# A change to a kernel

A Trainium2 kernel in Tile. Each change is traced through the code before it is run; then its result is given, and at the end why.

## The inputs

The reference program's inputs, by name, type and shape:

~~~text
x: float32 [8, 512, 32, 32]
L0_conv_gn_w: float32 [512]
L0_conv_gn_b: float32 [512]
L0_conv_qkv_w: float32 [1536, 512]
L0_conv_qkv_b: float32 [1536]
L0_conv_proj_w: float32 [512, 512]
L0_conv_proj_b: float32 [512]
L1_conv_gn_w: float32 [512]
L1_conv_gn_b: float32 [512]
L1_conv_wq: float32 [512, 512]
L1_conv_bq: float32 [512]
L1_conv_wk: float32 [512, 512]
L1_conv_bk: float32 [512]
L1_conv_wv: float32 [512, 512]
L1_conv_bv: float32 [512]
L1_conv_wp: float32 [512, 512]
L1_conv_bp: float32 [512]
~~~

## The kernel

This version passes the check below. Parts that the changes do not touch are left out, as marked.

~~~python
import math
from contextlib import ExitStack
import concourse.bass as bass
import concourse.tile as tile
from concourse import bass_isa, mybir
from concourse._compat import with_exitstack
from concourse.masks import make_identity
F32 = mybir.dt.float32
F32R = mybir.dt.float32r
BF = mybir.dt.bfloat16
F16 = mybir.dt.float16
I32 = mybir.dt.int32
# ... lines 13 to 15 left out
P = 128
B, C, HH, WW = 8, 512, 32, 32
T = HH * WW
CC = C // P
NT = T // P
NH = T // 512
# ... lines 22 to 36 left out
V_GN0W, V_GN0B, V_PB0, V_GN1W, V_GN1B, V_BQ, V_BK, V_BP, V_BV, V_QKB = range(0, 40, 4)
V_HB = V_QKB + 2 * PAIRS
V_N = V_HB + HEADS
WP0, WQ1, WK1, WV1, WP1, NQ1, NK1, NV1 = range(8)
# ... lines 41 to 50 left out
):
    nc = tc.nc
    PSUM = bass.MemoryType.PSUM
    class InOrder:
# ... lines 55 to 74 left out
        def do(self, cost, work, ready=None):
            if InOrder.planned:
                ready = pe.t + 0.25 if ready is None else ready
                self.fill(ready)
                self.t = max(self.t, ready) + cost
            work()
            return self.t
        def later(self, name, cost, work, ready=0.0, within=30.0):
            if InOrder.planned:
                self.chores.append((name, cost, work, max(ready, pe.t), pe.t + within))
            else:
                work()
# ... lines 87 to 109 left out
        def settle(self, what):
            while True:
                i = next((i for i, c in enumerate(self.chores) if c[0] == what), None)
                if i is None:
                    return
                self.begin(i)
    dve, act, pe = InOrder(nc.vector), InOrder(nc.scalar), InOrder(nc.tensor)
    def elements(n):
        return 0.21 + n * 0.957e-3
    def chore():
        dve.fill(pe.t)
    def awaits(t):
        pe.t = max(pe.t, t + 0.1)
    x_v = x.rearrange("b (cc p) h w -> b p cc (h w)", p=P)
    out_v = out.rearrange("b (cc p) h w -> b p cc (h w)", p=P)
    const = ctx.enter_context(tc.tile_pool(name="const", bufs=1))
    small = ctx.enter_context(tc.tile_pool(name="small", bufs=4))
    dram = ctx.enter_context(tc.tile_pool(name="dram", bufs=1, space=bass.MemoryType.DRAM))
    vec = const.tile([P, V_N], F32, name="vec")
# ... lines 129 to 142 left out
    with tc.tile_pool(name="band", bufs=1) as band:
# ... lines 144 to 162 left out
    def stat_tiles(n, nm):
        return (
            small.tile([P, n, NH, 6], F32, tag=f"gst{n}", name=f"gst_{nm}"),
            small.tile([P, n, 2], F32, tag=f"gmv{n}", name=f"gmv_{nm}"),
        )
    def aggregate(mv, st, i):
        dve.bn_aggr(mv[:, i, :], st[:, i, :, :].rearrange("p a s -> p (a s)"))
    def norm_steps(
        src, dst, wcol, bank, nm, ccs=range(CC), fine=False, put=None, mv=None, apply=None
    ):
        n, c0 = len(ccs), ccs[0]
        put = put or (lambda hf, cost, work: work())
        if mv is None:
            st, mv = stat_tiles(n, nm)
# ... lines 177 to 183 left out
        ps = bank(f"gps_{nm}")[:, 0:n]
        mm(ps, lhsT=gavg, rhs=mv[:, :, 0], start=True, stop=True)
# ... lines 186 to 209 left out
        for hf in range(NH):
# ... lines 211 to 220 left out
        for _ in norm_steps(src, dst, wcol, bank, nm):
# ... lines 222 to 234 left out
    with ExitStack() as fast:
        wts = fast.enter_context(tc.tile_pool(name="wts", bufs=1))
        def pair_ps(name):
            return ps_s.tile([P, 2, 512], F32, tag="s", name=name)
        def av_bank(name):
            return ps_v.tile([P, 512], F32, tag="v", name=name)
        def score_bank(name):
            return pair_ps(name)[:, 0, :]
        def bank(name):
# ... lines 244 to 247 left out
        raw_p = fast.enter_context(tc.tile_pool(name="raw", bufs=2))
        l1p = fast.enter_context(tc.tile_pool(name="l1p", bufs=1))
        wm_d = [dram.tile([P, 2, CC // 2, C // 2], F32, tag=f"wm{n}", name=f"wm_d{n}") for n in range(4)]
        x1_d = [[[dram.tile([P, 2, 512], F32, tag=f"x1_{b}_{r}_{hf}", name=f"x1_d{b}_{r}_{hf}")
# ... lines 252 to 255 left out
        cut, at = {}, 0
# ... lines 257 to 291 left out
        with tc.tile_pool(name="p1w", bufs=1) as p1w, tc.tile_pool(
            name="p1", bufs=2
        ) as p1, tc.tile_pool(name="ps_1", bufs=8, space=PSUM) as ps_1:
# ... lines 295 to 298 left out
            col = {n: 0 for n in ("qmax", "kmax", "vmax", "qmin", "kmin", "vmin")}
# ... lines 300 to 317 left out
            def split_weights(raw, g, cs):
# ... lines 319 to 321 left out
                def second():
                    dve.tensor_tensor(low, raw, high.bitcast(F32), ALU.subtract)
                    dve.scalar_tensor_tensor(
                        mix, low.bitcast(F32), -SH, high.bitcast(F32), ALU.mult, ALU.add
                    )
# ... lines 327 to 363 left out
            u_ring = l1p.tile([P, 2, 512], F32, tag="rs", name="u_ring")
# ... lines 365 to 372 left out
            def three(nm, left, right):
                a, m = (one(f"{nm}_{i}") for i in range(2))
                pairs = [(left[i][cc], right[i][cc]) for i in range(2) for cc in range(CC)]
# ... lines 376 to 428 left out
            stage = [raw_p.tile([P, T], F32, tag="raw", name=f"stage_{i}") for i in range(2)]
# ... lines 430 to 432 left out
            gbb = l1p.tile([P, CC, 32], F32, tag="acc1", name="gbb")
# ... lines 434 to 437 left out
            def bias(i):
# ... lines 439 to 480 left out
            def spread0(c):
                d, mean, var, root, rstd, step, off = cols0(c)
# ... lines 483 to 509 left out
            def keep(outs, isk, hf):
# ... lines 511 to 529 left out
            second = []
# ... lines 531 to 616 left out
                    t = raw_p.tile([P, T], F32, tag="raw", name=f"rest_{i}").rearrange(
                        "p (c n) -> p c n", c=CC
                    )
# ... lines 620 to 655 left out
            for b in range(B):
                for hf in range(NH):
                    if hf == 0:
                        ahead = norm(b + 1, None if b else mv1) if b + 1 < B else iter(())
                        if b == 0:
                            side = [chores(), after(4, ahead)]
                        else:
                            side = [one_by_one(split_half(b, 1)), every_second(ahead)]
# ... lines 664 to 667 left out
                    else:
# ... lines 669 to 674 left out
                        side = [ahead]
                    n = 0
                    for _ in blocks(b, hf):
# ... lines 678 to 680 left out
                        if hf == 1 and b + 1 < B and n == (4 if b else 1):
                            for _ in ahead:
                                pass
                            side = [one_by_one(split_half(b + 1, 0))]
# ... lines 685 to 712 left out
        qkp = fast.enter_context(tc.tile_pool(name="qkp", bufs=2))
        ptp = fast.enter_context(tc.tile_pool(name="ptp", bufs=4))
        partp = fast.enter_context(tc.tile_pool(name="partp", bufs=6))
        aop = fast.enter_context(tc.tile_pool(name="aop", bufs=5))
        l2p = fast.enter_context(tc.tile_pool(name="l2p", bufs=1))
# ... lines 718 to 725 left out
        QUAD = P // 4
# ... lines 727 to 762 left out
        def settle(what):
            while True:
                i = next((i for i, (_, name, _) in enumerate(dealt) if name == what), None)
                if i is None:
                    break
                dealt.pop(i)[2]()
            dve.settle(what)
        ao = {}
        CAST_BY_DMA, CAST_BY_DVE, BY_DMA, HELD = (0, 1, 4), (6,), PAIRS * NH * NT + 10, CC + 2
        def load_pair(b, j, u=None):
# ... lines 773 to 776 left out
                    raw = aop.tile([P, NH, 512], F32, tag="ao", name="raw_first").rearrange(
                        "p h n -> p (h n)"
                    )
                else:
                    raw = raw_p.tile([P, T], F32, tag="raw", name=f"raw_{nm}_{i}")
# ... lines 782 to 785 left out
            def whole(raw, _, i):
# ... lines 787 to 791 left out
            vt = qkp.tile([P, NT, P], F16, tag="v", name=f"v_{nm}")
            todo = (qt, kt, vt.rearrange("p t d -> p (t d)"))
            if b == 0:
                vfs[j] = xp.tile([P, 2, 256], F32, tag="x", name=f"vf_{nm}")[:, :, 0:P]
            def quants(i):
                for n, step in enumerate((quant, quant2, *([whole] if i == 2 and b == 0 else []))):
                    name, work = "qk" if i < 2 else "qv", lambda step=step: step(raws[i], todo[i], i)
                    if u is None or InOrder.planned:
                        dve.later(name, 0.7, work, pe.t + 12.0, 45.0)
                    else:
                        at = u + (7, 9, 15)[i] + n + (8 if b and j else 0)
                        dealt.append((at, name, work))
                        if (i, n) == (0, 1):
                            dealt.append((at, "qk", fetch_v))
# ... lines 806 to 813 left out
            if u is None or InOrder.planned:
                dve.later("qk", 0.0, fetch_v)
            return qt, kt, vt
        spare = l1p.tile([P, 7, CC // 2, 256], F32, tag="g", name="spare")
        def attention():
            units = [(b, j, hf, s) for b in range(B) for j in range(PAIRS) for hf in range(NH)
                     for s in range(NT)]
            pairs = {}
            pairs[0, 0] = load_pair(0, 0)
            pts, parts, avs, sms, rss, ready, put_off = {}, {}, {}, {}, {}, {}, {}
            st_free, at_hand = [0.0, 0.0], set()
            aside = l2p.tile([P, 3, NT // 2, 256], F32, tag="vsum", name="aside")
            def scores(u):
                b, j, hf, s = units[u]
                if hf == 0 and s == 0:
                    settle("qk")
                nm = f"{b}_{j}_{hf}"
                qt, kt, _ = pairs[b, j]
                st = pair_ps(f"st_{nm}_{s}")
                if (u < 8 or u % 4 == 1) and fold_left[0] > HELD:
                    fold_step()
                awaits(st_free[-2])
                for i, r in enumerate(HALF):
                    mm(
                        st[:, i, :], lhsT=kt[r, bass.ts(s, P)],
# ... lines 839 to 844 left out
                elif u < BY_DMA and s in CAST_BY_DMA:
                    at = (u // NT * len(CAST_BY_DMA) + CAST_BY_DMA.index(s)) % 3
                    pt = spare[:, 1 + 2 * at : 3 + 2 * at].rearrange("p i k n -> p i (k n)")
                else:
                    pt = ptp.tile([P, 2, 512], F32, tag="p", name=f"pt_{nm}_{s}")
                there = act.do(
                    1.12, lambda: act.activation(pt, st, AF.Exp, scale=esc),
                    max(pe.t + 0.25, ready.get(u - 4, 0.0) + 0.1),
                )
                st_free.append(there)
                pts[u] = pt, there
            def split(u):
                b, j, hf, s = units[u]
                pt, there = pts.pop(u)
                if not InOrder.planned:
                    for v in [v for v in put_off if v < u - 2]:
                        put_off.pop(v)()
                    deal(u)
                else:
                    for v in list(put_off):
                        at_hand.add(v)
                        dve.later("sum", elements(1024), put_off.pop(v), pe.t, 9.0)
                if plain(b, s):
                    parts[u], ready[u] = pt, there
# ... lines 869 to 871 left out
                def rest():
                    dve.tensor_tensor(two[:, 1], pt, two[:, 0], ALU.subtract)
# ... lines 874 to 878 left out
                def cast(copy=act.copy):
                    at_hand.add(u)
                    copy(two[:, 0], pt)
                    done_at = act.t if copy == act.copy else there + 1.5
                    dve.later("sum", elements(1024), rest, done_at + 0.1, 9.0)
# ... lines 884 to 889 left out
                else:
                    act.later("cast", 1.02, cast, there, 7.0)
            def need(u):
                if u in put_off:
                    put_off.pop(u)()
                while u not in ready:
                    e, name = (act, "cast") if u not in at_hand else (dve, "sum")
                    e.begin(next(i for i, c in enumerate(e.chores) if c[0] == name))
            def over_keys(us):
                need(us[-1])
                awaits(ready[us[-1]])
                pe.t += 0.12
                for u in us:
# ... lines 903 to 905 left out
                    if plain(b, s):
                        for i in range(4):
                            r = slice(i * QUAD, (i + 1) * QUAD)
# ... lines 909 to 913 left out
                    for w in range(2):
                        for i in range(4):
                            r = slice(i * QUAD, (i + 1) * QUAD)
                            mm(
                                avs[b, j, hf][r, :], lhsT=pairs[b, j][2][:, s, r],
# ... lines 919 to 921 left out
            def totals(us):
                pe.t += 0.12
                for u in us:
# ... lines 925 to 929 left out
                    for n in range(4):
                        row = sms[b, j, hf][n * QUAD : (n + 1) * QUAD, :]
                        if plain(b, s):
                            mm(row, lhsT=ones[:, 0:QUAD], rhs=parts[u - 4 + n // 2 * 4][:, n % 2, :],
                               start=False, stop=True)
                        else:
                            mm(row, lhsT=ones16, rhs=parts[u][:, n // 2, n % 2, :], start=(s == 0),
                               stop=(s == NT - 1))
                    for v in (u - 4, u) if plain(b, s) else (u,):
                        del parts[v]
            def finish(b, j, hf, u):
                nm = f"{b}_{j}"
                if hf == 0:
                    if b:
                        settle("ao")
                    ao[b, j] = aop.tile([P, NH, 512], F32, tag="ao", name=f"ao_{nm}")
                    if b == 0 and j % 2 == 1:
                        rss[b, j] = kept_u[:, 0:2].rearrange("p h k n -> p h (k n)")
                    else:
                        rss[b, j] = l1p.tile([P, NH, 512], F32, tag="rs", name=f"rs_{nm}")
                aot, rs = ao[b, j], rss[b, j]
                act.do(0.6, lambda: act.copy(aot[:, hf, :], avs.pop((b, j, hf))))
                act.do(0.6, lambda: act.copy(rs[:, hf, :], sms.pop((b, j, hf))))
                if hf == 0:
                    return
                del rss[b, j]
                n = b * PAIRS + j
                apart = small.tile([P, 2, 16], F32, tag="apart", name=f"apart_{nm}")
                for w in range(2):
                    nc.sync.dma_start(
                        apart[:, w, :],
                        rs[2 * w * QUAD : 2 * (w + 1) * QUAD : QUAD].rearrange(
                            "r h (p k) -> r h p k", k=16
                        ),
# ... lines 964 to 969 stand in the diff
                    dve.reciprocal(r, r)
                    nc.sync.dma_start(rs_d[n].rearrange("r (p k) -> (r p) k", k=16), r)
                    for i, r in enumerate(HALF):
                        nc.sync.dma_start(
                            rs[r], rs_d[n][2 * i : 2 * i + 2, :].partition_broadcast(CH)
                        )
                    if InOrder.planned:
                        dve.later("ao", elements(1100), divide, dve.t + 7.0, 20.0)
                    else:
                        dealt.append((u + (20 if j < PAIRS - 1 else 13), "ao", divide))
                if InOrder.planned:
                    dve.later("ao", 0.4, spread, pe.t + 5.0, 8.0)
                else:
                    dealt.append((u + (12 if j < PAIRS - 1 else 7), "ao", spread))
            for u in (0, 2, 4):
                for i in (u, u + 1):
                    scores(i)
                    split(i)
                yield 0
            for u in range(0, len(units), 4):
                b, j, hf, s = units[u]
                if hf == 0 and s == 0:
                    n = b * PAIRS + j + 1
                    if n < B * PAIRS:
                        pairs[divmod(n, PAIRS)] = load_pair(*divmod(n, PAIRS), u)
                    settle("qv")
# ... lines 996 to 1008 left out
                    two(split, u + 6)
                    two(scores, u + 8)
                elif dense:
                    over_keys((u, u + 1))
                    totals((u, u + 1))
                    two(split, u + 6)
                    two(scores, u + 8)
                    over_keys((u + 2, u + 3))
                    totals((u + 2, u + 3))
                else:
                    over_keys(range(u, u + 4))
                    totals(range(u, u + 4))
                    two(split, u + 6)
                    two(scores, u + 8)
                if s == NT - 4:
                    finish(b, j, hf, u)
                two(split, u + 8)
                pe.t += 0.15
                last = (j, hf, s) == (PAIRS - 1, NH - 1, NT - 4)
                yield b + last
        xts, sums, wms, wps, mvs = {}, {}, {}, {}, {}
        def load_x2(b, dma):
            xts[b] = l1p.tile([P, CC, T], F32, tag="h", name=f"h2_{b}")
# ... lines 1032 to 1039 stand in the diff
            pieces = [(wps[0][:, cc, :], w_sq[WP0][:, cc, :]) for cc in range(CC)] + [
                (xts[0][:, cc, bass.ts(hf, 512)], x_v[0, :, cc, bass.ts(hf, 512)])
                for hf in range(NH) for cc in range(CC)
            ]
            for n, (dst, src) in enumerate(pieces):
                dealt.append((u + 3 * n, "load", lambda dst=dst, src=src: tc.add_manual_dep(
                    nc.sync.dma_start(dst, src).ins, dve.last.name, IN_ORDER, reason="order"
                )))
        def wm_tiles(b):
            two = [
                ptp1.tile([P, 4, CC // 2, C // 2], F32, tag="p1", name=f"wm_{b}_{n}")
                for n in range(2)
            ]
            wms[b] = [t[:, i : i + 2] for t in two for i in (0, 2)]
            return wms[b]
# ... lines 1055 to 1062 stand in the diff
                for oc in range(CC):
                    ps = bank(f"pj_{b}_{hf}_{oc}")
                    for cc in range(CC):
                        mm(
                            ps, lhsT=wp0[:, cc, bass.ts(oc, P)], rhs=ao[b, cc][:, hf, :],
                            start=(cc == 0), stop=(cc == CC - 1),
                        )
                    xx = xts[b][:, oc, bass.ts(hf, 512)]
                    def evict():
                        dve.scalar_tensor_tensor(
                            xx, ps, vec[:, V_PB0 + oc : V_PB0 + oc + 1], xx, ALU.add, ALU.add
                        )
                        nc.sync.dma_start(x1_d[b][oc // 2][hf][:, oc % 2, :], xx)
                    def stats(oc=oc, hf=hf, xx=xx):
                        dve.bn_stats(st[:, oc, hf, :], xx)
                        if hf == NH - 1:
                            aggregate(mvs[b], st, oc)
                    dve.do(elements(550), evict)
                    dve.later("pj", 0.62 + 0.2 * hf, stats, within=4.0)
                    chore()
                if hf + 1 < NH:
                    yield -1
            settle("pj")
            for k in [k for k in ao if k[0] == b]:
                del ao[k]
        K0, K1 = slice(0, CC // 2), slice(CC // 2, CC)
        tt = dve.tensor_tensor
        def quarters(b, hf):
            return [
                xts[b][:, k, hf * 512 + i * 256 : hf * 512 + (i + 1) * 256]
                for k in (K0, K1) for i in range(2)
            ]
        def norm1(b, bank=bank):
            def at(cc, hf):
                return xts[b][:, cc, bass.ts(hf, 512)]
            def put(hf, cost, work):
                if hf == 0:
                    dve.do(cost, work)
                else:
                    dve.later("h", cost, work, within=27.0)
            def put_sum(hf, i, work):
                if hf == 0:
                    dve.later("t4" if i == 3 else "t", elements(512), work, within=10.0 + 2.0 * i)
                else:
                    put(hf, elements(512), work)
            for n, _ in enumerate(norm_steps(
# ... lines 1109 to 1114 stand in the diff
                    for hf in range(NH):
                        h11, h12, h21, h22 = quarters(b, hf)
                        t1, t2, t4 = (sums[b][:, i, hf] for i in range(3))
                        for i, args in enumerate((
                            (t1, h12, h11), (t2, h22, t1), (h12, h22, h12), (t4, h21, t2)
                        )):
                            put_sum(hf, i, lambda args=args: tt(*args, ALU.subtract))
                yield
        def inverse1(b, hf, acc):
            nm = f"l1_{b}_{hf}"
            sm = row_sums([acc[:, bass.ts(i, P)] for i in range(4)], score_bank, nm)
            rs = l1p.tile([P, 512], F32, tag="rs1", name=f"rs1_{b}_{hf}")
            n = b * NH + hf
            rest = inverse(sm, rs[:, 0:P], NR0 + n * 4, rs1_d[n], nm)
            def spread():
                rest()
                nc.sync.dma_start(
                    rs, rs1_d[n].rearrange("(o r) n -> o (r n)", o=1).partition_broadcast(P)
# ... lines 1133 to 1141 stand in the diff
                k = left.shape[1]
# ... lines 1143 to 1149 stand in the diff
            work = (
                (0, x, True, keep, 0), (1, y, True, add, 0), (2, x, False, keep, 1),
                (3, y, True, keep, 2), (4, x, False, add, 2), (6, y, False, add, 1),
# ... lines 1153 to 1163 stand in the diff
        def a_block(b, hf, gq, u):
            h11, h3, h21, h22 = quarters(b, hf)
            t1, t2, t4 = (sums[b][:, i, hf] for i in range(3))
            a11, a12, s3, a22, s1, s2, s4 = (wa[:, i] for i in range(7))
            g11, g12, g21, g22, v1, v2, v4 = slots(gq)
            def biased(dst, ps, row):
                for t in range(2):
                    e = 2 * row + t
                    there = act.do(0.42, lambda: act.activation(
                        dst[:, t, :], ps[:, t, :], AF.Identity, bias=gb[:, e : e + 1]
                    ))
                return there
            def keep(n, ps):
                return biased(u[n], ps, min(n, 1))
            for step in seven(
                f"g_{b}_{hf}",
                ((a11, h11), (a12, h21), (s2, t2), (s3, h3), (s1, t1), (s4, h22), (a22, t4)),
                keep, lambda ps: biased(g12, ps, 0),
                lambda n, ps: dve.do(
                    elements(512), lambda: tt((g11, g21, g22)[n], ps, u[n], ALU.add)
                ),
            ):
                if hf == 0 and step == 3 and b > 0:
                    load_wm(b)
                if hf == 0 and step in (2, 5):
                    settle("t" if step == 2 else "t4")
                if step == 7:
                    for args in (
                        (v1, g11, g12, ALU.subtract), (g12, g22, g12, ALU.add),
                        (v2, g22, v1, ALU.subtract), (v4, g21, v2, ALU.subtract),
                    ):
                        if hf == 0:
                            dve.later("g", elements(512), lambda args=args: tt(*args))
                        else:
                            dve.do(elements(512), lambda: tt(*args))
                yield step
        def from_tokens(nm, b, n, rights, whole, add):
            h11, h3, h21, h22 = quarters(b, n)
            t1, t2, t4 = (sums[b][:, i, n] for i in range(3))
# ... lines 1203 to 1208 left out
            return seven(
                nm,
                ((h11, r11), (h21, r21), (t2, v2), (t1, v3), (h3, v1), (t4, r22), (h22, v4)),
                lambda n, ps: act.do(0.59, lambda: act.copy(u[n], ps)),
                whole,
                lambda n, ps: add(n, ps, u[n]),
                av_bank if spare else bank,
            )
        def v_block2(b, n, vt):
# ... lines 1218 to 1220 left out
            def part(row, col):
                m = n * NT // 2 + 2 * row
                return vt[:, m : m + 2, col * 256 : (col + 1) * 256]
            return from_tokens(
                f"v2ps_{b}_{n}", b, n, (w11, w21, w22, v1, v2, v3, v4),
                lambda ps: act.do(0.59, lambda: act.copy(part(0, 1), ps)),
                lambda i, ps, u: dve.do(
                    elements(512), lambda: tt(part(*((0, 0), (1, 0), (1, 1))[i]), ps, u, ALU.add)
                ),
            )
        def s_block(b, hf, n, gq, pts, gather):
            g11, v3, g21, g22, v1, v2, v4 = slots(gq)
            pts[n] = ptp1.tile([P, NT // 2, 512], F32, tag="p1", name=f"p2_{b}_{hf}_{n}")
            def part(row, col):
                return pts[n][:, 2 * row : 2 * row + 2, col * 256 : (col + 1) * 256]
            def exp(dst, src, ready=None):
                return act.do(
                    0.62, lambda: act.activation(dst, src, AF.Exp, scale=SM1), ready
                )
            def add(i, ps, u):
                dst = part(*((0, 0), (1, 0), (1, 1))[i])
                there = dve.do(elements(512), lambda: tt(dst, ps, u, ALU.add))
                exp(dst, dst, there + 0.1)
                if i == 1:
                    gather(pts[n], 1)
                return there
            def whole(ps):
                there = exp(part(0, 1), ps)
                gather(pts[n], 0)
                return there
            return from_tokens(
                f"s2_{b}_{hf}_{n}", b, n, (g11, g21, g22, v1, v2, v3, v4), whole, add
            )
        def o_run(b, hf, vt, vs, ps_, pts, acc, rx, between):
            a11, s3, a12, a22 = (
                vt[:, m * NT // 2 : (m + 1) * NT // 2, r * 256 : (r + 1) * 256]
                for m, r in ((0, 0), (0, 1), (1, 0), (1, 1))
            )
            s1, s2, s4 = (vs[:, i] for i in range(3))
# ... lines 1260 to 1262 left out
            t1, t2, t4 = ps_
            nm = f"o2_{b}_{hf}"
            u = [kept_u[:, i] for i in range(3)]
            rs = None
            at = ((0, 0), (1, 0), (1, 1))
            def add(n, ps):
                return dve.do(elements(512), lambda: tt(u[n], ps, u[n], ALU.add))
            def scale(c, col):
                w = rs[:, col * 256 : (col + 1) * 256].rearrange("p (o n) -> p o n", o=1)
                tt(*([c] + list(bass.broadcast_tensor_aps(c, w))), ALU.mult)
            def put(row, col, c):
                r = rx[row, col]
                for t in range(2):
                    e = 2 * row + t
# ... lines 1277 to 1279 left out
                c0 = hf * 512 + col * 256
                nc.sync.dma_start(out_v[b, :, 2 * row : 2 * row + 2, c0 : c0 + 256], r)
            def whole(ps):
                settle("o")
                settle("o0")
                w = rs[:, 256:512].rearrange("p (o n) -> p o n", o=1)
                there = dve.do(elements(512), lambda: tt(
                    *([u[0]] + list(bass.broadcast_tensor_aps(ps, w))), ALU.mult
                ))
                dve.later("o3", 2 * elements(256), lambda: put(0, 1, u[0]), within=8.0 + 12.0 * hf)
                return there
            def finish(n):
                row, col = at[n]
                dve.later(f"o{n}", elements(512), lambda: scale(u[n], col), rs_there, 15.0 + 30.0 * hf)
                dve.later(f"o{n}", 2 * elements(256), lambda: put(row, col, u[n]), rs_there, 15.0 + 30.0 * hf)
            final = b == B - 1
            rs_there = 0.0
            for step in seven(
                nm,
                ((a11, b11), (a12, b21), (s2, t2), (s3, t3), (s1, t1), (s4, b22), (a22, t4)),
                lambda n, ps: act.do(0.59, lambda: act.copy(u[n], ps)), whole, add,
            ):
                if step == 1:
                    settle("p2")
                    yield 1
                elif step == 3:
                    settle("p3")
                if step == 2 + (hf == NH - 1 and not final):
                    settle("acc")
                    rs = inverse1(b, hf, acc)
                    rs_there = pe.t + 9.5
                if step == 4:
                    finish(0)
                    yield from between[0]()
                elif step == 5:
                    settle("p4")
                    finish(2)
                    yield from between[1]()
                elif step == 6:
                    yield from between[2]()
                    finish(1)
                    settle("o")
                    settle("o0")
# ... lines 1323 to 1326 left out
                elif step == 7:
                    yield 1
                chore()
            if hf == 0 or final:
                settle_o()
        def settle_o():
            for n in ("o0", "o2", "o1", "o3"):
                settle(n)
        def load_x1(b, hf, row, col, rx, pool=None):
            nm = f"x1_{b}_{hf}_{row}_{col}"
            if pool is None:
                t = xp.tile([P, 2, 256], F32, tag="x", name=nm)
            else:
                t = pool.tile([P, NH, 512], F32, tag="ao", name=nm)[:, 0, :].rearrange(
                    "p (t n) -> p t n", t=2
                )
            rx[row, col] = t
            act.dma_start(t, x1_d[b][row][hf][:, :, col * 256 : (col + 1) * 256])
        def run(*blocks, at, also=None):
            for steps in zip(*blocks):
                if steps[0] == also:
                    fold_step()
                if steps[0] in (at, also):
                    yield 1
                if also is not None and steps[0] > also:
                    i = next((i for i, c in enumerate(dve.chores) if c[0] == "wm"), None)
                    if i is not None:
                        dve.begin(i)
                chore()
        def layer1(b, steps):
# ... lines 1357 to 1362 left out
            if b == 0:
                settle("t")
                fold_step()
            alike = [range(NH)] if b == B - 1 else [range(n, n + 1) for n in range(NH)]
            vs = l2p.tile([P, 3, NT // 2, 256], F32, tag="vsum", name=f"vsum_{b}")
            def a_run(hf):
                u = [(kept_u if hf else vs)[:, i, 0:2] for i in range(3)]
                gq = l1p.tile([P, 7, CC // 2, 256], F32, tag="g", name=f"g_{b}_{hf}")
                yield from run(
                    a_block(b, hf, gq, u), at=6 - hf, also=None if (b, hf) != (0, 0) else 3
                )
                return gq
            gq = yield from a_run(0)
            settle_o()
            vt = l1p.tile([P, NT, C], F32, tag="v", name=f"v2_{b}")
            if b == 0:
                settle("wm")
            for ns in alike:
                if NH - 1 in ns:
                    settle("h")
                yield from run(*(v_block2(b, n, vt) for n in ns), at=5 - ns[0])
            del wms[b]
            s1, s2, s4 = (vs[:, i] for i in range(3))
            a11, a21, a12, a22 = (
                vt[:, m * NT // 2 : (m + 1) * NT // 2, r * 256 : (r + 1) * 256]
                for m in range(2) for r in range(2)
            )
            for args in (
                (s1, a21, a22, ALU.add), (s2, s1, a11, ALU.subtract),
                (a21, a11, a21, ALU.subtract), (s4, a12, s2, ALU.subtract),
            ):
                dve.later("v", elements(1024), lambda args=args: tt(*args), within=50.0)
            settle("g")
            ahead = None
            for hf in range(NH):
                last = hf == NH - 1
                if last:
                    gq = yield from a_run(1)
                rx = {}
                for row, col in ((0, 0), (1, 1), (1, 0)):
                    load_x1(b, hf, row, col, rx)
                acc = l1p.tile([P, 512], F32, tag="acc1", name=f"acc1_{b}_{hf}")
                pts, rows = {}, []
                def gather(pt, row, acc=acc, rows=rows):
                    for i in range(2):
                        rows.append(pt[:, 2 * row + i, :])
                        if len(rows) > 1:
                            two = rows[0] if len(rows) == 2 else acc, rows[-1]
                            dve.later(
                                "acc", elements(512), lambda two=two: tt(acc, *two, ALU.add), act.t,
# ... lines 1413 to 1417 left out
                t1, t2, t4 = ps_
                for ns in alike:
                    yield from run(
                        *(s_block(b, hf, n, gq, pts, gather) for n in ns),
                        at=3 + 2 * hf - ns[0],
                    )
                    if ns[0] == 0:
                        (p11, p12) = (pts[0][:, :, c * 256 : (c + 1) * 256] for c in range(2))
                        dve.later(
                            "p", elements(1024),
                            lambda t1=t1, p11=p11, p12=p12: tt(t1, p12, p11, ALU.subtract),
                            act.t, 12.0,
                        )
                p21, p22 = (pts[1][:, :, c * 256 : (c + 1) * 256] for c in range(2))
                settle("p")
                def third(p12=p12, p22=p22):
                    settle("acc")
                    tt(p12, p22, p12, ALU.subtract)
                dve.later(
                    "p2", elements(1024), lambda t1=t1, t2=t2, p22=p22: tt(t2, p22, t1, ALU.subtract),
                    0.0, 0.5,
                )
                dve.later("p3", elements(1024), third, act.t, 9.0)
                dve.later(
                    "p4", elements(1024), lambda t4=t4, t2=t2, p21=p21: tt(t4, p21, t2, ALU.subtract),
                    act.t, 14.0,
                )
# ... lines 1445 to 1450 stand in the diff
                between = [lambda: iter((1,)), lambda: iter(()), lambda: iter(())]
                if b + 1 < B and last:
                    def first():
                        nonlocal ahead
                        yield -1
                        yield from project(b + 1, score_bank)
                        yield 2
                        ahead = norm1(b + 1, score_bank)
                        next(ahead)
                    def more():
                        next(ahead)
                        yield from ()
                    between = [first, more, more]
                yield from o_run(b, hf, vt, vs, ps_, pts, acc, rx, between)
            return ahead
        def fold():
            wm = wm_tiles(0)
            def wa_rows(e):
                return wa[:, e // 2 : e // 2 + 3 : 2, e % 2, :]
            def wm_rows(e):
                return wm[e // 2][:, :, e % 2, :]
            row = l1p.tile([P, C], F32, tag="acc1", name="gn1_row")
            nc.sync.dma_start(row, vbias[2:3, :].partition_broadcast(P))
            wide = spare[:, 0].rearrange("p k n -> p (k n)")[:, 0 : 2 * CC * 32].rearrange(
                "p (i e n) -> p i e n", i=2, e=CC
            )
            room = l1p.tile([P, C], F32, tag="rs1", name="fold_room")
            def through(i):
                w, _, col = ((NQ1, NK1, V_BQ), (NV1, WP1, V_BV))[i]
                z = small.tile([P, CC], F32, tag="z", name=f"z{i}")
                for e in range(CC):
                    dealt.append((0, "fold", lambda e=e: dve.tensor_tensor_reduce(
                        room, wn[w][:, e, :], row, 1.0, 0.0, ALU.mult, ALU.add,
                        accum_out=z[:, e : e + 1],
                    )))
                def last():
                    dve.tensor_add(z, z, vec[:, col : col + CC])
                    widen(wide[:, i], z)
                dealt.append((0, "fold", last))
            def room_for(name):
                return (score_bank if InOrder.planned else bank)(name)
            for i, (rows, lw, rw) in enumerate(((wa_rows, NQ1, NK1), (wm_rows, NV1, WP1))):
                for e in range(CC):
# ... lines 1494 to 1501 left out
                    act.do(0.6, lambda: act.copy(rows(e), ps.rearrange("p (a n) -> p a n", a=2)))
# ... lines 1503 to 1505 left out
                settle("fold")
                dst, w = ((gb, NK1), (ob, WP1))[i]
                by_channel, _ = weigh(
                    room_for, room, lambda e, w=w: wn[w][:, e, :], wide[:, i], f"f{i}"
# ... lines 1510 to 1512 left out
                if i == 0:
                    dve.tensor_copy(dst, tot)
                    a11, a12, a21, a22, s1, s2, s4 = (wa[:, i] for i in range(7))
                    for args in (
                        (s1, a21, a22, ALU.add), (s2, s1, a11, ALU.subtract),
                        (a21, a11, a21, ALU.subtract), (s4, a12, s2, ALU.subtract),
                    ):
                        dealt.append((0, "wa", lambda args=args: tt(*args)))
                    yield
                    load_first(24)
                else:
                    dve.tensor_add(dst, tot, vec[:, V_BP : V_BP + CC])
            (m11, m12), (m21, m22), (v1, v2), (v3, v4) = ([t[:, i] for i in range(2)] for t in wm)
            for args in (
                (v1, m11, m12, ALU.subtract), (v2, m22, v1, ALU.subtract),
                (v3, m22, m12, ALU.add), (v4, m21, v2, ALU.subtract),
            ):
                dve.later("wm", elements(1024), lambda args=args: tt(*args), within=24.0)
            def keep():
                for t, dst in zip(wm, wm_d):
                    nc.sync.dma_start(dst, t)
            dve.later("wm", 0.0, keep, within=24.0)
        def check_sums():
            bad = small.tile([P, 3], F32, tag="bad", name="bad")
            ge = raw_p.tile([P, T], F32, tag="raw", name="ge")[:, 0 : NR0 + NR1]
            for cs, lo, hi in (
                (slice(0, NR0), RS0_LO, RS0_HI), (slice(NR0, NR0 + NR1), RS_LO, RS_HI)
# ... lines 1540 to 1560 left out
        def advance():
            nonlocal done
            done = next(att, B)
        def others():
            steps = None
            for b in range(B):
                if steps is None:
                    yield from project(b)
                    steps = norm1(b)
                steps = yield from layer1(b, steps)
        folding = fold()
        fold_left = [4 * CC * 2 + 4]
        def fold_step():
            fold_left[0] -= 1
            next(folding, None)
        act.activation(const.tile([P, 1], F32, name="first_exp"), esc, AF.Exp)
        for _ in range(6):
# ... lines 1578 to 1581 left out
        for _ in range(LEAD - 1):
# ... lines 1583 to 1585 left out
        settle("wa")
# ... lines 1587 to 1592 left out
        for _, name, work in dealt:
            dve.later(name, 0.7, work, pe.t + 10.0, 24.0)
# ... lines 1595 to 1600 left out
    with tc.If(redo > 0):
        with ExitStack() as gen:
            general_phase2(
                gen, tc, x_v, out_v, w_sq, vbias, vec, q_d, k_d, v_d, scl, rcp, bhi, esc, group_norm
            )
def general_phase2(
    ctx, tc, x_v, out_v, w_sq, vbias, vec, q_d, k_d, v_d, scl, rcp, bhi, esc, group_norm
):
    nc = tc.nc
    PSUM = bass.MemoryType.PSUM
    const = ctx.enter_context(tc.tile_pool(name="gconst", bufs=1))
    small = ctx.enter_context(tc.tile_pool(name="gsmall", bufs=4))
# ... lines 1613 to 1615 left out
    t4 = ctx.enter_context(tc.tile_pool(name="t4", bufs=5))
# ... lines 1617 to 1621 left out
    def bank(name):
# ... lines 1623 to 1627 left out
    vb1 = const.tile([P, C], F32, name="vb1")
    nc.sync.dma_start(vb1, vbias[1:2, :].partition_broadcast(P))
    wres = const.tile([P, 5, CC, C], F32, name="wres")
# ... lines 1631 to 1647 left out
        raw = rawp.tile([P, T], F32, tag="raw", name=f"grqk_{g}")
# ... lines 1649 to 1658 left out
        ps = big_ps(f"gsm_{g}_{t}")
        for hf in range(NH):
# ... lines 1661 to 1676 left out
        for hf in range(NH):
# ... lines 1678 to 1692 left out
            raw = rawp.tile([P, 2, C], F32, tag="raw", name=f"grv_{b}_{t}")
# ... lines 1694 to 1700 left out
    def head(g, ao):
# ... lines 1702 to 1738 left out
        for hf in range(NH):
            nc.scalar.copy(un[0 : CH + 1, bass.ts(hf, 512)], av[hf][0 : CH + 1, :])
        sums = small.tile([P, NT], F32, tag="sums", name=f"sums_{g}")
        nc.sync.dma_start(sums, un[CH : CH + 1, :].rearrange("o (p j) -> o p j", j=NT))
        rs = small.tile([P, NT], F32, tag="rs", name=f"grs_{g}")
# ... lines 1744 to 1750 left out
    def project(w, src, xt, bcol, hf, nm):
        for oc in range(CC):
            ps = bank(f"{nm}_{hf}_{oc}")
            for cc in range(CC):
                nc.tensor.matmul(
                    ps,
                    lhsT=wres[:, w, cc, bass.ts(oc, P)],
                    rhs=src[:, cc, :],
                    start=(cc == 0),
                    stop=(cc == CC - 1),
                )
            xs_ = xt[:, oc, bass.ts(hf, 512)]
            nc.vector.scalar_tensor_tensor(
                xs_, ps, vec[:, bcol + oc : bcol + oc + 1], xs_, ALU.add, ALU.add
            )
    def layer1(b, xt):
# ... lines 1767 to 1772 left out
        for cc in range(CC):
# ... lines 1774 to 1793 left out
        vt = act.tile([P, NT, C], F32, tag="v", name=f"gv2_{b}")
# ... lines 1795 to 1827 left out
        for hf in range(NH):
# ... lines 1829 to 1857 left out
    for b in range(B):
# ... lines 1859 to 1861 left out
        ao = act.tile([P, CC, T], F32, tag="ah", name=f"gao_{b}")
        for h in range(HEADS):
            head(b * HEADS + h, ao)
        for hf in range(NH):
# ... lines 1866 to 1868 left out
_OUT = ((B, C, HH, WW), "float32")
def _layout(i):
# ... lines 1871 to 1876 left out
    def col(v):
# ... lines 1878 to 1895 left out
def kernel(**inputs):
# ... lines 1897 to 1903 left out
    arrays, args = {}, []
    for name in _INS:
        a = _np.ascontiguousarray(laid[name])
        arrays[f"in_{name}_dram"] = a
        args.append(nc.dram_tensor(f"in_{name}_dram", a.shape, _mybir.dt.from_np(a.dtype), kind="ExternalInput").ap())
    dt = _mybir.dt.from_np(_np.dtype(_OUT[1]))
    args.append(nc.dram_tensor("out_0_dram", _OUT[0], dt, kind="ExternalOutput").ap())
# ... lines 1911 to 1914 left out
~~~

## The check

Each version is built for the chip and then run in the instruction-level simulator with its race detector on. The run must end, and the outputs must be finite and agree with the reference within bounds. A version can fail by a data race, a semaphore race, a deadlock, NaN or inf, wrong values, a read of memory that it has not written, or a refusal by the build. The simulator fills memory that was never written with NaN and refuses most reads of bytes that still belong to an earlier tile. Tile gives a tile its slot at its first write; tiles of one tag take their slots in the order in which the code first writes them, while other ready work may be reordered; a deadlock over slots is found when the kernel is built. The race detector takes semaphore waits and drains, with what follows from them, as order. Queue order serves between TensorE's matmuls and transposes, except in the row-tile case below; on another engine it does not order a compute instruction's write after an earlier compute instruction's read, whatever the distance. It also counts as data races, when nothing orders them, two engines on one PSUM bank and 32-partition quadrant, reads included; two matmuls from different row tiles of one tiling mode into one bank and quadrant; and two Pool instructions in which different Q7 cores both read or both write the same 16 partitions, the cores being counted from each operand's start partition. A wait on an engine's compute instruction covers its earlier compute instructions. Most reads of SBUF or PSUM bytes last written under another tensor's name are refused, padding included.

## Change 1, to the kernel above

~~~diff
--- before.py
+++ after.py
@@ -964,6 +964,8 @@
                     )
                 def divide():
                     dve.scalar_tensor_tensor(aot, aot, scl[:, 2:3], rs, ALU.mult, ALU.mult)
+                    if b and j == 1:
+                        first_sums(b)
                 def spread():
                     r = rcs[:, n * 16 : (n + 1) * 16]
                     dve.tensor_add(r, apart[:, 0, :], apart[:, 1, :])
@@ -1032,8 +1034,10 @@
             for hf in range(NH):
                 dma(xts[b][:, :, bass.ts(hf, 512)], x_v[b, :, :, bass.ts(hf, 512)])
         def load_wp(b, dma):
-            wps[b] = l2p.tile([P, CC, C], F32, tag="sums", name=f"wp0_{b}")
-            dma(wps[b], w_sq[WP0])
+            wps[b] = w = l2p.tile([P, 6, CC // 2, C // 2], F32, tag="sums", name=f"wp0_{b}")
+            dma(w[:, 0:2].rearrange("p i k n -> p (i k) n"), w_sq[WP0][:, :, 0 : C // 2])
+            dma(w[:, 2], w_sq[WP0][:, CC // 2 :, C // 2 :])
+            dma(w[:, 3:6], wp_d[:, 0:3])
         def load_first(u):
             wps[0] = l2p.tile([P, CC, C], F32, tag="sums", name="wp0_0")
             xts[0] = l1p.tile([P, CC, T], F32, tag="h", name="h2_0")
@@ -1055,8 +1059,99 @@
         def load_wm(b):
             for t, src in zip(wm_tiles(b), wm_d):
                 act.dma_start(t, src)
+        wp_d = dram.tile([P, 4, CC // 2, C // 2], F32, tag="wp", name="wp_d")
+        def combine_wp():
+            wc = l2p.tile([P, 3, NT // 2, 256], F32, tag="vsum", name="wp_combined").rearrange(
+                "p a (s k) n -> p (a s) k n", k=2
+            )
+            a11, a12, a21, a22 = (
+                wps[0][:, k * CC // 2 : (k + 1) * CC // 2, m * 256 : (m + 1) * 256]
+                for m in range(2) for k in range(2)
+            )
+            s2, s3, s1, s4 = (wc[:, i] for i in range(4))
+            for args in (
+                (s1, a21, a22, ALU.add), (s2, s1, a11, ALU.subtract),
+                (s3, a11, a21, ALU.subtract), (s4, a12, s2, ALU.subtract),
+            ):
+                dve.later("wc", elements(512), lambda args=args: tt(*args), within=20.0)
+            dve.later("wc", 0.0, lambda: nc.sync.dma_start(wp_d, wc[:, 0:4]), within=20.0)
+        def add_bias(b):
+            for cc in range(CC):
+                act.later("xb", 1.05, lambda cc=cc: act.activation(
+                    xts[b][:, cc, :], xts[b][:, cc, :], AF.Identity,
+                    bias=vec[:, V_PB0 + cc : V_PB0 + cc + 1],
+                ), pe.t + 17.0, 24.0)
+        def first_sums(b):
+            for cc in range(CC // 2):
+                h = ao[b, cc]
+                dve.later("at", elements(512), lambda h=h: tt(
+                    h[:, :, 256:512], h[:, :, 256:512], h[:, :, 0:256], ALU.subtract
+                ), within=30.0)
+        def project_seven(b):
+            settle("at")
+            settle("ao")
+            act.settle("xb")
+            st, mvs[b] = stat_tiles(CC, f"b{b}")
+            w = wps.pop(b)
+            a11, a12, a22, s2, s3, s1 = (w[:, i] for i in range(6))
+            s4 = l1p.tile([P, 512], F32, tag="acc1", name=f"wp4_{b}").rearrange(
+                "p (k n) -> p k n", k=2
+            )
+            act.dma_start(s4, wp_d[:, 3])
+            t2 = l1p.tile([P, NH, 512], F32, tag="rs", name=f"at2_{b}").rearrange(
+                "p k (h n) -> p k h n", h=NH
+            )
+            left, right = slice(0, 256), slice(256, 512)
+            def second(k):
+                tt(t2[:, k], ao[b, 2 + k][:, :, right], ao[b, k][:, :, right], ALU.subtract)
+            for k in range(2):
+                dve.do(elements(512), lambda k=k: second(k))
+            for hf in range(NH):
+                h11, t1, h21, h22 = (
+                    [ao[b, c + k][:, hf, n] for k in range(2)] for c in (0, 2) for n in (left, right)
+                )
+                th = [t2[:, k, hf] for k in range(2)]
+                q11, q12, q21, q22 = quarters(b, hf)
+                at = pair_ps(f"pj_{b}_{hf}")
+                banks = iter((at[:, 0, :], at[:, 1, :]))
+                def into(q, row, col, full, hf=hf):
+                    def add(ps):
+                        there = dve.do(elements(512), lambda: tt(q, ps, q, ALU.add))
+                        if full is not None:
+                            nc.sync.dma_start(x1_d[b][row][hf][:, :, col * 256 : (col + 1) * 256], q)
+                        return there
+                    return add
+                def stats(oc, hf=hf):
+                    dve.bn_stats(st[:, oc, hf, :], xts[b][:, oc, bass.ts(hf, 512)])
+                    if hf == NH - 1:
+                        aggregate(mvs[b], st, oc)
+                keeps = [into(q, *at_, None) for q, at_ in ((q11, (0, 0)), (q21, (1, 0)), (q22, (1, 1)))]
+                adds = [into(q, *at_, 1) for q, at_ in ((q11, (0, 0)), (q21, (1, 0)), (q22, (1, 1)))]
+                for step in seven(
+                    f"pj_{b}_{hf}",
+                    ((a11, h11), (a12, h21), (s2, th), (s3, h11), (s1, t1), (s4, h22), (a22, h21)),
+                    lambda n, ps: keeps[n](ps), into(q12, 0, 1, 1), lambda n, ps: adds[n](ps),
+                    lambda _: next(banks), True,
+                ):
+                    if step in (1, 2):
+                        for k in range(2):
+                            h = (h11, h21)[step - 1][k]
+                            args = (h, th[k], h) if step == 1 else (h, h, th[k])
+                            dve.do(elements(256), lambda args=args: tt(*args, ALU.subtract))
+                    for oc in {6: (2, 3), 7: (0, 1)}.get(step, ()):
+                        dve.later("pj", 0.62 + 0.2 * hf, lambda oc=oc: stats(oc), within=4.0)
+                    chore()
+                if hf + 1 < NH:
+                    yield -1
+            settle("pj")
+            for k in [k for k in ao if k[0] == b]:
+                del ao[k]
         def project(b, bank=bank):
+            if b:
+                yield from project_seven(b)
+                return
             settle("ao")
+            combine_wp()
             st, mvs[b] = stat_tiles(CC, f"b{b}")
             wp0 = wps.pop(b)
             for hf in range(NH):
@@ -1109,6 +1204,8 @@
                 at, at, V_GN1W, bank, f"b{b}", put=put, mv=mvs[b]
             )):
                 if n == 2:
+                    if b == 0:
+                        settle("wc")
                     sums[b] = l2p.tile(
                         [P, 3, NH, CC // 2, 256], F32, tag="sums", name=f"sums2_{b}"
                     )
@@ -1133,9 +1230,10 @@
                 )
             dve.later("o", 0.25, spread, pe.t + 4.0, 5.0)
             return rs
-        def seven(nm, pairs, keep, whole, add, bank=bank):
+        def seven(nm, pairs, keep, whole, add, bank=bank, alone=False):
             nonlocal turn
-            turn ^= 1
+            turn ^= not alone
+            free, side = ([0.0, 0.0], 0) if alone else (busy, turn)
             x, y = (bank(f"{nm}_{i}").rearrange("p (t n) -> p t n", t=2) for i in range(2))
             def product(n, ps, start):
                 left, right = pairs[n]
@@ -1143,7 +1241,8 @@
                 for t in range(2):
                     for i in range(k):
                         mm(
-                            ps[:, t, :], lhsT=left[:, i, bass.ts(t, P)], rhs=right[:, i, :],
+                            ps[:, t, :], lhsT=left[:, i, bass.ts(t, P)],
+                            rhs=right[i] if type(right) is list else right[:, i, :],
                             start=start and t == 0 and i == 0, stop=(i == k - 1),
                             skip_group_check=True,
                         )
@@ -1153,11 +1252,13 @@
                 (5, x, False, whole, None),
             )
             for i, (n, ps, start, out, m) in enumerate(work):
-                awaits(free[(i + turn) % 2])
+                if not alone:
+                    side = turn
+                awaits(free[(i + side) % 2])
                 product(n, ps, start)
-                free[(i + turn) % 2] = out(ps) if m is None else out(m, ps)
+                free[(i + side) % 2] = out(ps) if m is None else out(m, ps)
                 yield i + 1
-        free = [0.0, 0.0]
+        busy = [0.0, 0.0]
         turn = 0
         def slots(gq):
             return [gq[:, i] for i in (0, 3, 1, 5, 4, 2, 6)]
@@ -1445,6 +1546,7 @@
                 if last and b + 1 < B:
                     load_wp(b + 1, act.dma_start)
                     load_x2(b + 1, act.dma_start)
+                    add_bias(b + 1)
                 if done >= B:
                     load_x1(b, hf, 0, 1, rx, aop)
                 settle("v")
~~~

### Trace

1. Hunks in order.
 - `divide` queues `first_sums(b)` for b>0, j==1, in place on `ao[b,0]` and `ao[b,1]`.
 - `load_wp` fills a `[P,6,2,256]` tile of tag "sums" from `w_sq` and `wp_d`.
 - New code: DRAM `wp_d`, `combine_wp` (tag "vsum"), `add_bias` (ACT chores "xb"), `first_sums` (DVE chores "at"), and `project_seven` (tags "acc1", "rs", one `pair_ps`). `project` branches on b.
 - `norm1` settles "wc" at b==0 before `sums[0]`.
 - `seven` gains `alone`, list operands, and `busy` in place of `free`.
 - `layer1` calls `add_bias(b+1)` after the two loads.

2. Space. The old "sums" tile was 4*512 = 2048 floats, but `sums2` is already 3*2*2*256 = 3072. The new tile is 6*2*256 = 3072, so the slot does not grow. `wp_combined` has `vs`'s shape, 3072 floats, and becomes (a s)=6, k=2, n=256. `s4` is 512 floats in "acc1" and `t2` is 1024 in "rs", both sizes already held. No SBUF growth.

3. Weight blocks. In `combine_wp` the order is m outer, k inner: a11=(out 0,k 0), a12=(out 0,k 1), a21, a22. Then s1=a21+a22, s2=s1-a11, s3=a11-a21, s4=a12-s2. Slots 0..3 of `wc` hold s2,s3,s1,s4 and go to `wp_d`. `load_wp` puts chunks 0..3, columns 0:256 in w0,w1 (a11,a12), chunks 2:4 with columns 256: in w2 (a22), and `wp_d[:,0:3]` in w3..w5. The unpacking `a11, a12, a22, s2, s3, s1` matches, and s4 comes from `wp_d[:, 3]`. Closed.

4. Right operands. `first_sums` makes ao0,ao1 right = B12-B11 = T1. `second` gives T2 = B22-T1. After step 1, h11 becomes T2-B11 = B22-B12 = T3. After step 2, h21 becomes B21-T2, the sign `a_block` uses for t4. Product 0 reads h11 before step 1 and product 1 reads h21 before step 2. T3 is first read at item 4 and T4 at item 6. Closed.

5. Products. x holds P0, then P0+P2, then +P4, then +P5. y holds P1, then P3, then +P6. Results: q11 gets P0+P1; q21 gets (P0+P2)+(P3+P6); q22 gets P3+(P0+P2+P4); q12 gets the last x. `keeps` and `adds` index (q11,q21,q22) as `a_block` does, and q already holds x plus bias. `start and t == 0 and i == 0` clears the bank once; t=1 then finds clear bits and overwrites, as the Trainium skill describes for groups on disjoint columns. x and y are separate 2 KiB banks of one pair tile. Closed.

6. Are shapes legal? `right[i]` is `[P,256]` for h11, t1, h21, h22 and th. `t2[:,k]` is `[P,2,256]`, equal to `ao[..][:,:,right]`. Each add reads one PSUM tensor and one SBUF tensor on VectorE, within the skill's limit of one PSUM input. The quarters and the `x1_d` slices are `[P,2,256]`. All seven argument positions match, including `lambda _: next(banks), True`.

7. Bias. `add_bias` writes all of `xts[b]` on ACT, column `V_PB0+cc` for output chunk cc, after `load_x2`. `act.settle("xb")` comes before the first q write. The bias is added once. Closed.

8. Is `first_sums` early enough, and not too early? `finish` for j=1, hf=0 does `settle("ao")`, so ao[b,0] is divided. The j=1 divide precedes its own `first_sums`. The divide for j=1 is forced at j=2's finish, so "at" exists before `settle("at")`. Closed.

9. `wp_combined` against `aside`, bufs=1. If `aside` held splits of units 72 and 73, whose reads come after `project(0)` begins, `wc` would wait on later matmuls. The users of `aside` are in left-out lines. `spare` visibly serves the `BY_DMA` units, and `vfs` exists only for b==0, which suits the plain units of b=0, all read by unit 63. Nothing printed makes a conflict. `wc` versus `vs_0`: `settle("wc")` precedes `sums[0]`, which `a_block` needs, so the order holds and `wps[0]` is read before its slot is reused.

10. "acc1": the previous holder is acc of b-1, hf 1. Its last reads are in `inverse1` at step 3 of `o_run`, after `settle("acc")`; the project starts at step 4. The next `acc1` is made later in `layer1(b)`. Closed.

11. "rs", bufs=1: t2 lives across `yield -1`. Could attention of b+1 be between `finish` hf 0 and hf 1 at that point? rs of (b,3) is finished by `settle("ao")`. A finish of (b+1,0,0) comes two trips after the last trip of b. If it falls before t2's first write, t2 waits on a tile with later accesses. If it falls inside the yield, ACT's copy waits for PE. The driver that spends the yields is left out, so this remains possible, not shown.

12. Stats chores. `dve.later(..., lambda oc=oc: stats(oc), ...)` looks up `stats` when it runs, and `def stats(oc, hf=hf)` is rebound at hf=1. The replaced code passed a function with `hf=hf` bound. If an hf=0 chore is still queued at the rebind, st[:,oc,0,:] stays unwritten and `aggregate` would read it. The chores have `within=4.0`. Right after step 7 dve.t is past pe.t, so `chore()` may leave them. The attention trip on `yield -1` covers four units at 1.12 of ACT each, about 4.5, so a fill in or after the trip may take them. Whether one runs before the rebind lies in `fill`, `two` and the driver, all left out.

13. `seven` with `alone`: `turn ^= not alone` leaves turn unchanged, and `free` is local to the generator. Other callers re-read `turn` each item as before. These numbers only plan times. Apart from the new `combine_wp()`, `project(0)` keeps its old body. Closed.

14. Weighing. Algebra, shapes, slot sizes, DRAM order and settles all close. Two risks remain, both hanging on unseen driver lines: the late-bound `stats` (a read of unwritten statistics) and the "rs" tile across the yield (a deadlock). The riskiest new access is the hf=0 `bn_stats` chore. The forecast is a narrow pass.

Verdict before the run: it passes the check (chance of passing: 57 in 100).

### Result

The version deadlocked.

~~~text
DeadlockException: Deadlock detected!
Tile raw_2_1_2_7753 (needed by I-7754, InstDMACopy from kernel.py::782) is waiting for a slot of tag 'raw' of pool 'raw' (bufs=2); all of that tag's slots are held by raw_2_1_0_7480, raw_2_1_1_7482.
Tile at2_1_7702 (needed by I-7709, InstTensorTensor from kernel.py::64) is waiting for a slot of tag 'rs' of pool 'l1p' (bufs=1); all of that tag's slots are held by rs_2_0_7691.
If the tiles on a line above must be live at the same time, raise bufs= for their tag or give some of them another tag.
  line 2013, in kernel: with _tile.TileContext(nc) as tc:
~~~

## Trying a fix

Step 11 found it, in its first branch: at2_1_7702, wanted by I-7709, follows rs_2_0_7691 in "rs", whose later accesses stand behind it. The raw_2_1_2_7753 line is likely a consequence. T2 needs other space: h22 can hold it. Step 12's late-bound stats is mended too.

~~~diff
--- before.py
+++ after.py
@@ -1099,17 +1099,11 @@
             )
             act.dma_start(s4, wp_d[:, 3])
-            t2 = l1p.tile([P, NH, 512], F32, tag="rs", name=f"at2_{b}").rearrange(
-                "p k (h n) -> p k h n", h=NH
-            )
             left, right = slice(0, 256), slice(256, 512)
-            def second(k):
-                tt(t2[:, k], ao[b, 2 + k][:, :, right], ao[b, k][:, :, right], ALU.subtract)
-            for k in range(2):
-                dve.do(elements(512), lambda k=k: second(k))
             for hf in range(NH):
                 h11, t1, h21, h22 = (
                     [ao[b, c + k][:, hf, n] for k in range(2)] for c in (0, 2) for n in (left, right)
                 )
-                th = [t2[:, k, hf] for k in range(2)]
+                for k in range(2):
+                    dve.do(elements(256), lambda: tt(h22[k], h22[k], t1[k], ALU.subtract))
                 q11, q12, q21, q22 = quarters(b, hf)
                 at = pair_ps(f"pj_{b}_{hf}")
@@ -1130,15 +1124,19 @@
                 for step in seven(
                     f"pj_{b}_{hf}",
-                    ((a11, h11), (a12, h21), (s2, th), (s3, h11), (s1, t1), (s4, h22), (a22, h21)),
+                    ((a11, h11), (a12, h21), (s2, h22), (s3, h11), (s1, t1), (s4, h22), (a22, h21)),
                     lambda n, ps: keeps[n](ps), into(q12, 0, 1, 1), lambda n, ps: adds[n](ps),
                     lambda _: next(banks), True,
                 ):
-                    if step in (1, 2):
+                    if step in (1, 2, 3):
+                        dst, one_, other, op = (
+                            (h11, h22, h11, ALU.subtract), (h21, h21, h22, ALU.subtract),
+                            (h22, h22, t1, ALU.add),
+                        )[step - 1]
                         for k in range(2):
-                            h = (h11, h21)[step - 1][k]
-                            args = (h, th[k], h) if step == 1 else (h, h, th[k])
-                            dve.do(elements(256), lambda args=args: tt(*args, ALU.subtract))
+                            dve.do(elements(256), lambda: tt(dst[k], one_[k], other[k], op))
                     for oc in {6: (2, 3), 7: (0, 1)}.get(step, ()):
-                        dve.later("pj", 0.62 + 0.2 * hf, lambda oc=oc: stats(oc), within=4.0)
+                        dve.later(
+                            "pj", 0.62 + 0.2 * hf, lambda oc=oc, stats=stats: stats(oc), within=4.0
+                        )
                     chore()
                 if hf + 1 < NH:
~~~

The projection no longer asks for an "rs" slot. h22 holds T2 through product 2, after T3 and T4 are formed; step 3 adds T1 back before product 5 reads B22, at the price of one more fp32 rounding. No space is added, and Tile orders each overwrite after its reads. Six small DVE operations per half replace four and the two larger ones. Later slot conflicts in left-out lines and the tolerance remain risks; a pass is likelier. Chance of passing: 76 in 100.

The patched version passed the check.

The run confirms that dropping the "rs" tile ends the deadlock and that values stay in bounds; the patched version was not run on a chip. It does not test the `stats=stats` hunk alone. The patch cures the fault; product 5 gives up its untouched B22 and now waits for the step 3 additions. The forecast's "Six small DVE operations per half" is false: there are eight, two before `seven` and six inside.

## Why change 1 failed

A tile of a tag with bufs=1 can be first written only after the last use of the slot's holder; the check states that tiles of one tag are first written in code order. Attention runs ahead of the projection, so a half 0 `finish` opened a tile whose half 1 copy, DMAs and `divide` came later in the code. `divide` is DVE work, and so is the subtraction that asked for the slot: on the `InOrder` queue each waited for the other.

The kernel before the change was protected because its `project` took no "rs" tile.

On a chip. The build stops while the instructions are being ordered, so no program exists and nothing reaches a chip.

The trace in hindsight. Step 11 reached the place and left it. It wrote "If it falls before t2's first write, t2 waits on a tile with later accesses", then "possible, not shown", and step 14 forecast a pass. It never asked which engine those later accesses use. The printed `divide` is `dve.scalar_tensor_tensor(aot, aot, scl[:, 2:3], rs, ...)`, on the same in-order queue as `second`, so that case is a certain cycle.

It also did not measure how long attention holds the slot. `finish` takes it at half 0, half 1 comes 8 units later, and outside planned mode `divide` is dealt up to 20 units after that, against 16 units per pair. For b > 0 the next pair's `settle("ao")` closes one span at the latest just before opening the next.

Step 2 compared sizes only; equal size says nothing about who holds a single slot. Nor did the trace ask whether T2 needed a tile at all: B22 equals T2 + T1 up to rounding, and T1 stays in `ao`.

Step 12's late-bound `stats` is a second hazard. It does harm only if an hf=0 chore is still queued at the rebind, which the printed lines do not settle. The failing version never ran in the simulator, where a read of unwritten statistics would show. The patched version removes it with `stats=stats`, so its pass does not show whether it would have struck. Step 14 ranked this chore as the riskiest access, above the slot wait that stopped the build.

To carry over. When a change borrows a bufs=1 tag from a stream that runs interleaved with it, find the holder's last access and its engine. If that access, or anything it waits for, is queued behind the borrower's first write on an in-order queue, the build deadlocks.
